# A change to a kernel

A Trainium2 kernel in raw Bass. Each change is traced through the code before it is run; then its result is given, and at the end why.

## The inputs

From the reference program:

~~~python
kernel_name = 'mk_early_fusion_d1_tok_img4096_r4_e81023'
~~~

The reference program's inputs, by name, type and shape:

~~~text
x: float32 [16, 128, 64, 2]
txt: float32 [16, 32, 1024]
L0_tok_log_dt: float32 [128]
L0_tok_B: float32 [128, 64, 2]
L0_tok_inv_A_real: float32 [128, 64]
L0_tok_A_imag: float32 [128, 64]
L0_attn_Wq: float32 [1024, 1024]
L0_attn_Wk: float32 [1024, 256]
L0_attn_Wv: float32 [1024, 256]
L0_attn_Wo: float32 [1024, 1024]
L0_ffn_weight: float32 [1024, 1024]
L0_ffn_bias: float32 [1024]
L0_ffn_gate_w: float32 [8, 1024]
L0_ffn_in_channel_scale: float32 [8, 1024]
L0_ffn_out_channel_scale: float32 [8, 1024]
~~~

## The kernel

This version passes the check below. Parts that the changes do not touch are left out, as marked.

~~~python
import concourse.bass as bass
from concourse import mybir
from contextlib import ExitStack
import numpy as np
F32 = mybir.dt.float32
F16 = mybir.dt.float16
BF16 = mybir.dt.bfloat16
I32 = mybir.dt.int32
ALU = mybir.AluOpType
ACT = mybir.ActivationFunctionType
AX = mybir.AxisListType
P = 128
HEADS = 128
CH = 16
MODES = 64
LEN = 1024
JL = 128
IH = LEN // JL
ROUND = 12582912.0
TURN = 6.283184
HC = 8
def s4d_block(nc, par_d, xr_d, xi_d, digit_d, phase_d, h_d):
    with ExitStack() as ctx:
        def sb(name, shape, dt=F32):
            return ctx.enter_context(nc.sbuf_tensor(name, shape, dt))
        def sem(name):
            return ctx.enter_context(nc.semaphore(name))
        par = sb("s4_par", [P, 5, HEADS])
        xr = sb("s4_xr", [P, HEADS, CH])
# ... lines 30 to 42 stand in the diff
        low = sb("s4_low", [P, HEADS, JL])
        whole = sb("s4_whole", [P, HC, JL])
        ang = sb("s4_ang", [P, 2, HC, JL])
        lowp = sb("s4_lowp", [P, 2, HC, JL])
        g1 = sb("s4_g1", [P, 2, HC, IH, CH])
        g2 = sb("s4_g2", [P, 2, HC, IH, CH])
        ptmp = g1[:, :, :, :, :].rearrange("p s h i c -> p (s h i c)").rearrange("p (a h i) -> p a h i", a=2, i=IH)
        pang = g2[:, :, :, :, :].rearrange("p s h i c -> p (s h i c)").rearrange("p (a h i) -> p a h i", a=2, i=IH)
        hall = sb("s4_hall", [P, IH * CH, HEADS])
        ps = [[ctx.enter_context(nc.psum_tensor(f"s4_ps{s}{b}", [P, 4, P], F32)) for b in range(2)] for s in range(2)]
        loaded, loaded_x = sem("s4_loaded"), sem("s4_loaded_x")
        chain = sem("s4_chain")
# ... lines 55 to 72 stand in the diff
            sp.dma_start(digit[:, :], digit_d).then_inc(loaded, 16)
# ... lines 74 to 85 stand in the diff
            def link(ins):
                done[0] += 1
                ins.then_inc(chain, 1)
# ... lines 89 to 96 stand in the diff
                link(v.scalar_tensor_tensor(a, b, -0.693145751953125, a, ALU.mult, ALU.add))
                link(v.scalar_tensor_tensor(a, b, -1.42860682030941723e-6, a, ALU.mult, ALU.add))
                link(v.tensor_scalar(c, a, 1.0 / 5040, None, ALU.mult))
                for k in (720, 120, 24, 6, 2, 1):
# ... lines 101 to 115 stand in the diff
            link(v.tensor_scalar(turns[:, :], t[3], -1.0, None, ALU.mult))
            def fraction(out, y, shift):
                link(v.tensor_scalar(out, y, shift, ROUND, ALU.add, ALU.add))
                return v.scalar_tensor_tensor(out, out, ROUND, y, ALU.subtract, ALU.subtract)
            fraction(t[4], turns[:, :], 0.0).then_inc(trig_in, 1)
            fraction(t[5], turns[:, :], 0.25).then_inc(trig_in, 1)
            link(v.tensor_tensor(ptmp[:, 0, :, :], turns[:, :].unsqueeze(2).broadcast_to([P, HEADS, IH]),
# ... lines 123 to 130 stand in the diff
            dve.wait_ge(trig_out, 2)
            zr, zi, br, bi = t[8], t[9], par[:, 3, :], par[:, 4, :]
            link(v.tensor_tensor(zr, ez[:, :], t[5], ALU.mult))
            link(v.tensor_tensor(zi, ez[:, :], t[4], ALU.mult))
            link(v.tensor_scalar(zr, zr, 1.0, None, ALU.subtract))
            link(v.tensor_tensor(t[0], br, zr, ALU.mult))
            link(v.tensor_tensor(t[1], bi, zi, ALU.mult))
            link(v.tensor_tensor(t[10], t[0], t[1], ALU.subtract))
            link(v.tensor_tensor(t[0], br, zi, ALU.mult))
# ... lines 140 to 149 stand in the diff
            dve.wait_ge(trig_out, 4)
            dve.wait_ge(expo_out, 1)
            fr = t[8].unsqueeze(2).broadcast_to([P, HEADS, IH])
            fi = t[9].unsqueeze(2).broadcast_to([P, HEADS, IH])
            psin, pcos = pang[:, 0, :, :], pang[:, 1, :, :]
            link(v.tensor_tensor(psin, psin, pamp[:, :, :], ALU.mult))
            link(v.tensor_tensor(pcos, pcos, pamp[:, :, :], ALU.mult))
            a, b = ptmp[:, 0, :, :], ptmp[:, 1, :, :]
            link(v.tensor_tensor(a, pcos, fr, ALU.mult))
            link(v.tensor_tensor(b, psin, fi, ALU.mult))
            link(v.tensor_tensor(y1[0:MODES, :, :], a[0:MODES], b[0:MODES], ALU.subtract))
            link(v.tensor_tensor(y2[MODES:P, :, :], b[MODES:P], a[MODES:P], ALU.subtract))
            link(v.tensor_tensor(a, pcos, fi, ALU.mult))
            link(v.tensor_tensor(b, psin, fr, ALU.mult))
            link(v.tensor_tensor(a, a, b, ALU.add))
            link(v.tensor_scalar(y2[0:MODES, :, :], a[0:MODES], -1.0, None, ALU.mult))
# ... lines 166 to 205 stand in the diff
        def _(act):
# ... lines 207 to 241 stand in the diff
EPS = 1e-5
XS = 32.0
SHIFT = 4096.0
QKB = 5
A0, A1, BT = slice(0, 128), slice(128, 256), slice(256, 320)
FRONT = ["mean1", "var1", *(f"qk{j}{ab}" for j in (4, 0, 1, 2, 3) for ab in "ab"), "v01", "v2", "maxT"]
USES = ("atA00 atA01 atA10 atA11 atB o0 o1 mean1 o2 o3 o4 var1 o5 o6 o7 qk4a qk4b mean2 qk0a qk0b qk1a qk1b var2 "
# ... lines 249 to 252 left out
assert len(USES) % BANKS == 0
# ... lines 254 to 267 left out
def rest(nc, D, h_d, out_d):
    with ExitStack() as ctx:
        def sb(name, shape, dt=F32):
            return ctx.enter_context(nc.sbuf_tensor(name, shape, dt))
        def sem(name):
            return ctx.enter_context(nc.semaphore(name))
        wqk = sb("wqk", [P, 2, KB, QKB * 256], F16)
        wv = sb("wv", [P, 2, KB, 256], F16)
        wo = sb("wo", [P, 2, KB, DIM], F16)
        wf = sb("wf", [P, KB, DIM], F16)
        wg = sb("wg", [P, 2, KB, EXPERTS], F16)
        experts = sb("experts", [4 * EXPERTS, 2, DIM], F16)
        inv = sb("inv", [P, 8])
        fac = sb("fac", [P, 8])
        bias = sb("bias", [P, KB])
# ... lines 283 to 290 left out
        consts = sb("consts", [P, 8])
        weights_block(nc, D, locals())
        pairs_block(nc, D, h_d, out_d, locals())
def weights_block(nc, D, W):
    with ExitStack() as ctx:
        def sb(name, shape, dt=F32):
            return ctx.enter_context(nc.sbuf_tensor(name, shape, dt))
# ... lines 298 to 304 stand in the diff
        mx = sb("wl_largest", [P, 8])
        mxa = sb("wl_largest_all", [P, 8])
        scale = sb("scale", [P, 8])
        ehi = sb("ehi", [4 * EXPERTS, 2, DIM], F16)
# ... lines 309 to 324 stand in the diff
            sp.dma_start(emask[:, :], D["masks"]).then_inc(ld_c, 16)
# ... lines 326 to 337 stand in the diff
        def _(act):
            def hi(dst, src, k):
# ... lines 340 to 355 stand in the diff
            done = [0]
            def link(ins):
                done[0] += 1
                ins.then_inc(chain, 1)
                dve.wait_ge(chain, done[0])
            def largest(k, src, rows=slice(0, P)):
                return v.tensor_reduce(mx[rows, k:k + 1], src, AX.XY if len(src.shape) > 2 else AX.X, ALU.max, apply_absolute_value=True)
            def scales(cols):
                link(v.tensor_scalar(mxa[:, cols], mxa[:, cols], 1e-30, 1e30, ALU.max, ALU.min))
                link(v.tensor_scalar(inv[:, cols].bitcast(I32), mxa[:, cols].bitcast(I32), 0x7F800000, None, ALU.bitwise_and))
                v.tensor_scalar(scale[:, cols].bitcast(I32), inv[:, cols].bitcast(I32), -1.0, float(254 << 23), ALU.mult, ALU.add).then_inc(sc_ready, 1)
# ... lines 367 to 389 stand in the diff
            v.tensor_copy(W["identb"][:, :], emask[:, 0:P])
            v.tensor_copy(W["avg"][:, :], emask[:, P:2 * P])
# ... lines 392 to 403 stand in the diff
            for e in range(2):
# ... lines 405 to 418 stand in the diff
            pass
def pairs_block(nc, D, h_d, out_d, W):
    with ExitStack() as ctx:
        def sb(name, shape, dt=F32):
            return ctx.enter_context(nc.sbuf_tensor(name, shape, dt))
        def sem(name):
            return ctx.enter_context(nc.semaphore(name))
        wqk, wv, wo, wf, wg, experts, fac, bias = (W[n] for n in ("wqk", "wv", "wo", "wf", "wg", "experts", "fac", "bias"))
# ... lines 427 to 441 left out
        vv = sb("vv", [P, 2, 3, NKV, HD + 1], F16)
        att = sb("att", [P, 10, NKV, HD])
# ... lines 444 to 452 left out
        g1 = sb("g1_", [P, 3, 1])
# ... lines 454 to 457 left out
        sa = [ctx.enter_context(nc.psum_tensor(f"sa{b}", [P, 512], F32)) for b in range(3)]
        po = ctx.enter_context(nc.psum_tensor("po", [P, 512], F32))
        h_loaded, res_loaded, stored = sem("h_loaded"), sem("res_loaded"), sem("stored")
        stacked = [sem(f"stacked{j}") for j in range(QKB)]
        rows_loaded = sem("rows_loaded")
        pj_full = [sem(f"pj_full{b}") for b in range(BANKS)]
        pj_free = [sem(f"pj_free{b}") for b in range(BANKS)]
        sa_full = [sem(f"sa_full{b}") for b in range(3)]
        sa_free = [sem(f"sa_free{b}") for b in range(3)]
        po_full, po_free = sem("po_full"), sem("po_free")
        dchain, achain = {"front": sem("dchain_front"), "back": sem("dchain_back")}, {i: sem(f"achain{i}") for i in (1, 2)}
        init = sem("init")
        sum_ready, squared, rough, norm_ready, hi_made, x_ready = (
            {i: sem(f"{name}{i}") for i in (1, 2)} for name in ("sum_ready", "squared", "rough", "norm_ready", "hi_made", "x_ready"))
        rot_ready, rot_hi, rope_ready = sem("rot_ready"), sem("rot_hi"), sem("rope_ready")
        v_hi, qb_ready = sem("v_hi"), sem("qb_ready")
        split_hi, split_ready = ([sem(f"{name}{r}") for r in range(3)] for name in ("split_hi", "split_ready"))
        split_used = [sem("split_used0"), sem("split_used1"), po_full]
        at_hi = sem("at_hi")
        gexp_in, gexp_out, rout_ready = sem("gexp_in"), sem("gexp_out"), sem("rout_ready")
        y_hi, y_ready = sem("y_hi"), sem("y_ready")
        f_done = sem("f_done")
# ... lines 480 to 489 left out
        def steps(eng, program):
            program(Step(-1, back=False))
            with eng.Fori(0, NPAIR - 1) as p:
                program(Step(p))
            program(Step(NPAIR - 1, front=False))
        BB = [slice(256, 288), slice(288, 320)]
        AB = [A0, A1]
        @block.sync
        def _(sp):
            def step(s):
                p, q = s.p, s.q
                if s.front and s.back:
                    sp.wait_ge(y_ready, KB * p + CREDIT)
                if s.front:
                    sp.dma_start(xc[:, :, 0:256], h_d[q, :, :, :, :].rearrange("j i b h -> j i (b h)")).then_inc(h_loaded, 16)
                    sp.dma_start(xc[:, :, 256:320], D["txt"][q, :, :, :]).then_inc(h_loaded, 16)
                if s.back:
                    sp.wait_ge(stored, 16 * p + CREDIT)
                    sp.dma_start(h2[:, :, 0:256], h_d[p, :, :, :, :].rearrange("j i b h -> j i (b h)")).then_inc(res_loaded, 16)
                    sp.dma_start(h2[:, :, 256:320], D["txt"][p, :, :, :]).then_inc(res_loaded, 16)
                if s.front:
                    for n, j in enumerate((4, 0, 1, 2, 3)):
                        sp.wait_ge(rope_ready, QKB * q + n + 1)
                        parts = (0, 1, 0) if j == 4 else (0, 0, 1)
                        for g, hl in enumerate(parts):
                            for ab in range(2):
                                r = 32 * g + 16 * ab
                                dst = ks[r:r + 16, :, :] if j == 4 else qs[r:r + 16, 8 * j:8 * j + 8, :]
                                sp.dma_start(dst, rt[:, n % 2, ab, hl, :]).then_inc(stacked[n], 16)
                    read(sp, "maxT", s)
                    for hl in range(2):
                        sp.dma_start(qs[96 + hl:97 + hl, :, 0:256], mt[:, hl, 0:256]).then_inc(rows_loaded, 16)
                        for b in range(2):
                            sp.dma_start(qs[96 + hl:97 + hl, :, BB[b]].rearrange("p (k h) q -> p k h q", h=4),
                                         mt[0:NKV, hl, 256 + 128 * b:384 + 128 * b].rearrange("p (h q) -> p h q", h=4)).then_inc(rows_loaded, 16)
                if s.back:
                    sp.wait_ge(f_done, KB * (p + 1))
                    sp.dma_start(out_d[p, :, :, :], h2[:, :, :]).then_inc(stored, 16)
            steps(sp, step)
            sp.wait_ge(stored, 16 * NPAIR + CREDIT)
        @block.tensor
        def _(pe):
# ... lines 532 to 536 left out
            def split_product(out, w_hi, w_lo, x, cols=slice(0, T)):
                for k in range(KB):
                    mm(out, w_hi(k), x[:, 0, k, cols], start=(k == 0), stop=False)
                    mm(out, w_hi(k), x[:, 1, k, cols], start=False, stop=False)
                    last = mm(out, w_lo(k), x[:, 0, k, cols], start=False, stop=(k == KB - 1))
                return last
# ... lines 543 to 547 left out
            def step(s):
                p, q = s.p, s.q
                def scores(kv):
                    for b in range(2):
                        pe.wait_ge(sa_free[b], 16 * p + 8 + kv + CREDIT)
                        s_ = sa[b][:, :].rearrange("p (h q) -> p h q", h=4)
                        mm(s_, identb[:, :], maskK[:, 0:P].unsqueeze(1).broadcast_to([P, 4, P]), start=True, stop=False, skip_group_check=True)
                        mm(s_, ks[0:98, kv, AB[b]], qs[0:98, 4 * kv:4 * kv + 4, AB[b]],
# ... lines 556 to 560 left out
                    s_ = sa[2][:, 256:512].rearrange("p (b h q) -> p b h q", b=2, h=4)
                    mm(s_, identb[:, :], maskK[:, P:].rearrange("p (b q) -> p b q", b=2).unsqueeze(2).broadcast_to([P, 2, 4, 32]),
                       start=True, stop=False, skip_group_check=True)
                    mm(s_, ks[0:98, kv, 192:320], qs[0:98, 4 * kv:4 * kv + 4, BT].rearrange("p h (b q) -> p b h q", b=2),
                       start=False, stop=True, skip_group_check=True).then_inc(sa_full[2], 1)
                def values(kv):
                    pe.wait_ge(po_free, NKV * p + kv + CREDIT)
                    o = po[:, 0:330].rearrange("p (n d) -> p n d", n=10)
                    def weighted(n, terms):
                        for i, (sl, c, t) in enumerate(terms):
                            c = slice(c, c + 128)
                            mm(o[:, n, :], ph[:, 0, sl, c], vv[:, 0, t, kv, :], start=(i == 0), stop=False)
                            mm(o[:, n, :], ph[:, 0, sl, c], vv[:, 1, t, kv, :], start=False, stop=False)
                            last = mm(o[:, n, :], ph[:, 1, sl, c], vv[:, 0, t, kv, :], start=False, stop=(i == len(terms) - 1))
                        return last
                    for b in range(2):
                        pe.wait_ge(split_ready[b], NKV * p + kv + 1)
                        for h in range(4):
                            last = weighted(4 * b + h, [(b, 128 * h, b)])
                        last.then_inc(split_used[b], 1)
                    pe.wait_ge(split_ready[2], NKV * p + kv + 1)
                    for b in range(2):
                        last = weighted(8 + b, [(2, 128 * b, b), (2, 256 + 128 * b, 2)])
                    last.then_inc(po_full, 1)
                def attention():
# ... lines 586 to 592 left out
                    for kh in range(2):
                        for b in range(2):
                            ps, f = bank(f"atA{kh}{b}", s)
                            for h in range(4):
                                last = nc.tensor.transpose(ps[:, 128 * h:128 * h + 128], att[:, 4 * b + h, 4 * kh:4 * kh + 4, :].rearrange("p k d -> p (k d)"), ident[:, :])
                            last.then_inc(f, 1)
                    ps, f = bank("atB", s)
                    for kh in range(2):
                        for b in range(2):
                            last = nc.tensor.transpose(ps[:, 256 * kh + 128 * b:256 * kh + 128 * b + 128], att[:, 8 + b, 4 * kh:4 * kh + 4, :].rearrange("p k d -> p (k d)"), ident[:, :])
                    last.then_inc(f, 1)
                    read(pe, "atB", s)
                def o_product(m):
                    ps, f = bank(f"o{m}", s)
                    c = slice(128 * m, 128 * m + 128)
                    split_product(ps[:, 0:T], lambda k: wo[:, 0, k, c], lambda k: wo[:, 1, k, c], x2).then_inc(f, 1)
                def qk_product(j):
                    for a in range(2):
                        ps, f = bank(f"qk{j}{'ab'[a]}", s)
                        c = slice(256 * j + 128 * a, 256 * j + 128 * a + 128)
                        split_product(ps[:, 0:T], lambda k: wqk[:, 0, k, c], lambda k: wqk[:, 1, k, c], x1).then_inc(f, 1)
                def v_product(t):
# ... lines 615 to 618 left out
                    cols = (A0, A1, slice(192, 320))[t]
                    o = ps[:, 256 * (t % 2):256 * (t % 2) + 256]
                    for k in range(KB):
                        mm(o, x1[:, 0, k, cols], wv[:, 0, k, :], start=(k == 0), stop=False)
                        mm(o, x1[:, 0, k, cols], wv[:, 1, k, :], start=False, stop=False)
                        last = mm(o, x1[:, 1, k, cols], wv[:, 0, k, :], start=False, stop=(k == KB - 1))
                    if t >= 1:
                        last.then_inc(f, 1)
                def maxima_scores(kv):
# ... lines 628 to 632 left out
                    for b in range(2):
# ... lines 634 to 636 left out
                        for h in range(4):
                            last = mm(s[:, h, :], qs[0:96, 4 * kv + h, AB[b]], ks[0:96, kv, AB[b]], start=False, stop=(h == 3), skip_group_check=True)
                        last.then_inc(sa_full[b], 1)
# ... lines 640 to 642 left out
                    for b in range(2):
                        texts = qb[0:96, b, 4 * kv:4 * kv + 4, :].rearrange("p h q -> p (h q)")
                        mm(s[:, b, 0:128], texts, ks[0:96, kv, AB[b]], start=True, stop=False, skip_group_check=True)
                        last = mm(s[:, b, 128:160], texts, ks[0:96, kv, BB[b]], start=False, stop=(b == 1), skip_group_check=True)
                    last.then_inc(sa_full[2], 1)
                def maxima_by_head():
# ... lines 649 to 653 left out
                    for b in range(2):
                        last = nc.tensor.transpose(ps[0:NKV, 256 + 128 * b:384 + 128 * b], mxb[:, b, :], ident[:, :])
                    last.then_inc(f, 1)
                def gate_logits():
                    pe.wait_ge(x_ready[2], p + 1)
                    ps, f = bank("gate", s)
                    for t, cols in enumerate((A0, A1, BT)):
                        n = 64 if t == 2 else P
                        o = ps[0:n, 8 * t:8 * t + 8]
                        for k in range(KB):
                            mm(o, x2[:, 0, k, cols], wg[:, 0, k, :], start=(k == 0), stop=False)
                            mm(o, x2[:, 0, k, cols], wg[:, 1, k, :], start=False, stop=False)
                            last = mm(o, x2[:, 1, k, cols], wg[:, 0, k, :], start=False, stop=(k == KB - 1))
                    last.then_inc(f, 1)
                def routing_by_expert():
# ... lines 669 to 671 left out
                    for t, cols in enumerate((A0, A1, BT)):
                        n = 64 if t == 2 else P
                        last = nc.tensor.transpose(pt[:, cols], rr[0:n, t, :, :].rearrange("p a e -> p (a e)"), ident16[0:n, 0:n])
                    last.then_inc(f, 1)
                    read(pe, "routT", s)
                def in_scale(m):
                    ps, f = bank(f"in{m}", s)
                    mm(ps[:, 0:T], experts[:, 0, 128 * m:128 * m + 128], rT[:, :], start=True, stop=True).then_inc(f, 1)
                def ffn_product(m):
                    c = slice(128 * m, 128 * m + 128)
                    ps, f = bank(f"os{m}", s)
                    mm(ps[:, 0:T], experts[:, 1, c], rT[:, :], start=True, stop=True).then_inc(f, 1)
                    ps, f = bank(f"f{m}", s)
                    if m == 0:
                        pe.wait_ge(y_ready, KB * (p + 1) + CREDIT)
                    for k in range(KB):
                        mm(ps[:, 0:T], wf[:, k, c], x2[:, 0, k, :], start=(k == 0), stop=False)
                        last = mm(ps[:, 0:T], wf[:, k, c], x2[:, 1, k, :], start=False, stop=(k == KB - 1))
                    last.then_inc(f, 1)
# ... lines 691 to 740 left out
        def _(act):
            A = nc.scalar.activation
            nc.scalar.preload_act_table_set("natural_log_exp_and_others")
            def step(s):
# ... lines 745 to 748 left out
                def rough_rstd(i, pair):
                    ps = full(act, f"var{i}", s)
                    A(rstd[:, :], ps[:, 0:T], ACT.Ln, bias=consts[:, 0:1]).then_inc(achain[i], 1)
                    act.wait_ge(achain[i], pair + 1)
                    A(rstd[:, :], rstd[:, :], ACT.Exp, scale=-0.5).then_inc(rough[i], 1)
# ... lines 754 to 763 left out
                def v_high(t):
                    ps = full(act, "v01" if t < 2 else "v2", s)
                    A(vv[:, 0, t, :, 0:HD], ps[:, 256 * (t % 2):256 * (t % 2) + 256].rearrange("p (k d) -> p k d", k=NKV),
                      ACT.Copy, scale=1.0 / XS).then_inc(v_hi, 1)
# ... lines 768 to 770 left out
                def attention():
                    for kv in range(NKV):
                        for r in range(3):
# ... lines 774 to 776 left out
                            A(pf[:, r, :], sa[r][:, :], ACT.Exp, scale=fac[:, 0:1]).then_inc(sa_free[r], 1)
# ... lines 778 to 807 left out
                if s.back:
                    act.wait_ge(gexp_in, p + 1)
                    A(gl[:, :, :], gl[:, :, :], ACT.Exp, scale=fac[:, 2:3]).then_inc(gexp_out, 1)
# ... lines 811 to 820 left out
                if s.back:
                    for m in range(KB):
# ... lines 823 to 825 left out
                        A(os_[:, m % 2, :], ps[:, 0:T], ACT.Copy, scale=fac[:, 3:4]).then_inc(free(f"os{m}"), 1)
            steps(act, step)
        @block.gpsimd
        def _(pool):
            g = nc.gpsimd
            for s in (*pj_free, *sa_free, po_free, stored, y_ready, *stacked):
                pool.sem_inc(s, CREDIT)
# ... lines 833 to 835 left out
            g.memset(vv[:, 0, :, :, HD:HD + 1], 1.0).then_inc(init, 1)
            with pool.Fori(0, NPAIR) as p:
                for kv in range(NKV):
                    pool.wait_ge(split_hi[2], NKV * p + kv + 1)
                    g.tensor_tensor(ph[:, 1, 2, :], pf[:, 2, :], ph[:, 0, 2, :], ALU.subtract).then_inc(split_ready[2], 1)
        @block.vector
        def _(dve):
# ... lines 843 to 845 left out
            def step(s):
                p, q = s.p, s.q
                n_own = {"front": 0, "back": 0}
                def own(part, ins):
                    n_own[part] += 1
                    ins.then_inc(dchain[part], 1)
# ... lines 852 to 871 left out
                def low(i, pair, x, dst):
# ... lines 873 to 894 left out
                def v_low(t):
                    ps = full(dve, "v01" if t < 2 else "v2", s)
                    dve.wait_ge(v_hi, 3 * q + (2 if t < 2 else 3))
                    lo = v.scalar_tensor_tensor(vv[:, 1, t, :, 0:HD], ps[:, 256 * (t % 2):256 * (t % 2) + 256].rearrange("p (k d) -> p k d", k=NKV),
# ... lines 899 to 907 left out
                def maxima_split():
# ... lines 909 to 912 left out
                    for rows, cols in areas:
                        lo = v.scalar_tensor_tensor(mt[0:rows, 1, cols], ps[0:rows, cols], -1.0 / SHIFT, mt[0:rows, 0, cols], ALU.mult, ALU.subtract)
# ... lines 915 to 920 left out
                def attention():
# ... lines 922 to 939 left out
                    for kh in range(2):
                        lo = v.tensor_tensor(x2[:, 1, 4 * kh:4 * kh + 4, BT].rearrange("p h (b q) -> p b h q", b=2),
# ... lines 942 to 1046 left out
def fusion_kernel(nc, D, out_d):
    h_d = nc.dram_tensor("tok_result", (NPAIR, P, IH, 2, HEADS), F32, kind="Internal").ap()
    s4d_block(nc, D["par"], D["xr"], D["xi"], D["digit"], D["phase"], h_d)
    rest(nc, D, h_d, out_d)
def kernel(x, txt, L0_tok_log_dt, L0_tok_B, L0_tok_inv_A_real, L0_tok_A_imag, L0_attn_Wq, L0_attn_Wk, L0_attn_Wv,
# ... lines 1052 to 1056 left out
    def blocks(w, rows=None):
# ... lines 1058 to 1061 left out
    wq, wk, wv, wo, wf, wb, wg, ics, ocs = (np.asarray(a) for a in (
        L0_attn_Wq, L0_attn_Wk, L0_attn_Wv, L0_attn_Wo, L0_ffn_weight, L0_ffn_bias, L0_ffn_gate_w,
        L0_ffn_in_channel_scale, L0_ffn_out_channel_scale))
    arrays = {}
    arrays["par"] = np.stack([np.tile(log_dt, (P, 1)), twice(inv_a.T), twice(a_im.T), twice(B[..., 0].T), twice(B[..., 1].T)], 1)
# ... lines 1067 to 1070 left out
    cols = ((8 * j + h) * HD + 2 * i + a).reshape(-1)
# ... lines 1072 to 1080 left out
    arrays["digit"] = np.tile(np.concatenate([np.arange(JL), JL * np.arange(IH)]).astype(np.float32), (P, 1))
    phase = np.zeros((P, 4), np.float32)
# ... lines 1083 to 1086 left out
    ang = np.repeat(inv_freq, 8)[:, None] * pos[None]
# ... lines 1088 to 1102 left out
    feed, D = {}, {}
# ... lines 1104 to 1106 left out
        D[name] = nc.dram_tensor(f"in_{name}", value.shape, F32, kind="ExternalInput").ap()
# ... lines 1108 to 1114 left out
~~~

## The check

Each version is built for the chip and then run in the instruction-level simulator with its race detector on. The run must end, and the outputs must be finite and agree with the reference within bounds. A version can fail by a data race, a semaphore race, a deadlock, NaN or inf, wrong values, a read of memory that it has not written, or a refusal by the build. The simulator fills memory that was never written with NaN and refuses most reads of bytes that still belong to an earlier tile. The race detector takes semaphore waits and drains, with what follows from them, as order. Queue order serves between TensorE's matmuls and transposes, except in the row-tile case below; on another engine it does not order a compute instruction's write after an earlier compute instruction's read, whatever the distance. It also counts as data races, when nothing orders them, two engines on one PSUM bank and 32-partition quadrant, reads included; two matmuls from different row tiles of one tiling mode into one bank and quadrant; and two Pool instructions in which different Q7 cores both read or both write the same 16 partitions, the cores being counted from each operand's start partition. A wait on an engine's compute instruction covers its earlier compute instructions. Most reads of SBUF or PSUM bytes last written under another tensor's name are refused, padding included.

## Change 1, to the kernel above

~~~diff
--- before.py
+++ after.py
@@ -30,13 +30,13 @@
         xi = sb("s4_xi", [P, HEADS, CH])
         digit = sb("s4_digit", [P, JL + IH])
         phase = sb("s4_phase", [P, 4])
-        dt_ = sb("s4_dt", [P, HEADS])
-        ea = sb("s4_ea", [P, HEADS])
+        dtea = sb("s4_dtea", [P, 2, HEADS])
+        dt_, ea = dtea[:, 0, :], dtea[:, 1, :]
         decay = sb("s4_decay", [P, HEADS])
         turns = sb("s4_turns", [P, HEADS])
         ez = sb("s4_ez", [P, HEADS])
         small = sb("s4_small", [P, 12, HEADS])
-        smalli = sb("s4_smalli", [P, HEADS], I32)
+        smalli = sb("s4_smalli", [P, 2, HEADS], I32)
         pamp = sb("s4_pamp", [P, HEADS, IH])
         y1 = sb("s4_y1", [P, HEADS, IH])
         y2 = sb("s4_y2", [P, HEADS, IH])
@@ -55,18 +55,14 @@
         expo_in, expo_out = sem("s4_expo_in"), sem("s4_expo_out")
         low_amp = sem("s4_low_amp")
         trig_in, trig_out = sem("s4_trig_in"), sem("s4_trig_out")
-        chunk_step = sem("s4_chunk_step")
-        y_ready = sem("s4_y_ready")
-        ang_in, ang_out = sem("s4_ang_in"), sem("s4_ang_out")
-        gi_ready = sem("s4_gi_ready")
-        ps_full = [[sem(f"s4_ps_full{s}{b}") for b in range(2)] for s in range(2)]
-        ops_free = [ps_full[s][1] for s in range(2)]
-        copied = [sem("s4_copied_vector"), sem("s4_copied_scalar")]
+        y_ready, low_product = sem("s4_y_ready"), sem("s4_low_product")
+        whole_ready, ang_rounded, ang_in, ang_out = sem("s4_whole_ready"), sem("s4_ang_rounded"), sem("s4_ang_in"), sem("s4_ang_out")
+        gr_ready, gi_ready, g_ready, low_ready = sem("s4_gr_ready"), sem("s4_gi_ready"), sem("s4_g_ready"), sem("s4_low_ready")
+        multiplied, copied = sem("s4_multiplied"), sem("s4_copied")
         stored = sem("s4_stored")
         block = ctx.enter_context(nc.Block())
         NCHUNK = HEADS // HC
-        def copy_out(copy, q, s, b):
-            copy(hall[:, :, bass.ds(q * HC + 4 * b, 4)], ps[s][b][:, :, :].rearrange("p h c -> p c h")).then_inc(copied[b], 1)
+        FREE = 2
         @block.sync
         def _(sp):
             sp.dma_start(par[:, :, :], par_d).then_inc(loaded, 16)
@@ -74,12 +70,13 @@
             sp.dma_start(phase[:, :], phase_d).then_inc(loaded, 16)
             sp.dma_start(xr[:, :, :], xr_d).then_inc(loaded_x, 16)
             sp.dma_start(xi[:, :, :], xi_d).then_inc(loaded_x, 16)
-            sp.wait_ge(copied[0], NCHUNK + 1)
-            sp.wait_ge(copied[1], NCHUNK + 1)
-            for pr in range(CH // 2):
-                for b in range(2):
-                    sp.dma_start(h_d[pr, :, :, b, :], hall[:, 2 * pr + b:IH * CH:CH, :]).then_inc(stored, 16)
-            sp.wait_ge(stored, 16 * CH)
+            for half in range(2):
+                sp.wait_ge(copied, NCHUNK // 2 * (half + 1) + FREE)
+                heads = slice(HEADS // 2 * half, HEADS // 2 * (half + 1))
+                for pr in range(CH // 2):
+                    for b in range(2):
+                        sp.dma_start(h_d[pr, :, :, b, heads], hall[:, 2 * pr + b:IH * CH:CH, heads]).then_inc(stored, 16)
+            sp.wait_ge(stored, 2 * 16 * CH)
         @block.vector
         def _(dve):
             done = [0]
@@ -89,8 +86,8 @@
                 dve.wait_ge(chain, done[0])
             v = nc.vector
             t = [small[:, k, :] for k in range(12)]
-            def exact_exp(out, x):
-                a, b, c = t[0], t[1], t[2]
+            def exact_exp(out, x, n):
+                a, b, c = (small[:, n * k:n * k + n, :] for k in range(3))
                 link(v.tensor_scalar(a, x, 88.0, -87.0, ALU.min, ALU.max))
                 link(v.tensor_scalar(b, a, 1.4426950408889634, ROUND, ALU.mult, ALU.add))
                 link(v.tensor_scalar(b, b, ROUND, None, ALU.subtract))
@@ -101,15 +98,14 @@
                     link(v.scalar_tensor_tensor(c, c, 1.0 / k, a, ALU.add, ALU.mult))
                 link(v.tensor_scalar(c, c, 1.0, None, ALU.add))
                 link(v.tensor_scalar(b, b, 127.0, 8388608.0, ALU.add, ALU.mult))
-                link(v.tensor_copy(smalli[:, :], b))
-                link(v.tensor_tensor(out, c, smalli[:, :].bitcast(F32), ALU.mult))
+                link(v.tensor_copy(smalli[:, 0:n, :], b))
+                link(v.tensor_tensor(out, c, smalli[:, 0:n, :].bitcast(F32), ALU.mult))
             dve.wait_ge(loaded, 48)
-            exact_exp(dt_[:, :], par[:, 0, :])
-            exact_exp(ea[:, :], par[:, 1, :])
-            link(v.scalar_tensor_tensor(decay[:, :], ea[:, :], -1.0, dt_[:, :], ALU.mult, ALU.mult))
+            exact_exp(dtea[:, :, :], par[:, 0:2, :], 2)
+            link(v.scalar_tensor_tensor(decay[:, :], ea, -1.0, dt_, ALU.mult, ALU.mult))
             v.tensor_tensor(pamp[:, :, :], decay[:, :].unsqueeze(2).broadcast_to([P, HEADS, IH]),
                             digit[:, JL:].unsqueeze(1).broadcast_to([P, HEADS, IH]), ALU.mult).then_inc(expo_in, 1)
-            link(v.tensor_tensor(turns[:, :], par[:, 2, :], dt_[:, :], ALU.mult))
+            link(v.tensor_tensor(turns[:, :], par[:, 2, :], dt_, ALU.mult))
             link(v.tensor_scalar(turns[:, :], turns[:, :], float(1 / (2 * np.pi)), None, ALU.mult))
             link(v.tensor_scalar(t[3], turns[:, :], ROUND, None, ALU.add))
             link(v.scalar_tensor_tensor(t[3], t[3], ROUND, turns[:, :], ALU.subtract, ALU.subtract))
@@ -123,8 +119,8 @@
                                  digit[:, JL:].unsqueeze(1).broadcast_to([P, HEADS, IH]), ALU.mult))
             fraction(pang[:, 0, :, :], ptmp[:, 0, :, :], 0.0).then_inc(trig_in, 1)
             fraction(pang[:, 1, :, :], ptmp[:, 0, :, :], 0.25).then_inc(trig_in, 1)
-            exact_exp(ez[:, :], decay[:, :])
-            link(v.tensor_tensor(t[6], ea[:, :], ea[:, :], ALU.mult))
+            exact_exp(ez[:, :].unsqueeze(1), decay[:, :].unsqueeze(1), 1)
+            link(v.tensor_tensor(t[6], ea, ea, ALU.mult))
             link(v.tensor_tensor(t[7], par[:, 2, :], par[:, 2, :], ALU.mult))
             link(v.tensor_tensor(t[6], t[6], t[7], ALU.add))
             link(v.reciprocal(t[6], t[6]))
@@ -140,10 +136,10 @@
             link(v.tensor_tensor(t[1], bi, zr, ALU.mult))
             link(v.tensor_tensor(t[11], t[0], t[1], ALU.add))
             link(v.tensor_tensor(t[0], t[11], par[:, 2, :], ALU.mult))
-            link(v.tensor_tensor(t[1], t[10], ea[:, :], ALU.mult))
+            link(v.tensor_tensor(t[1], t[10], ea, ALU.mult))
             link(v.tensor_tensor(t[0], t[0], t[1], ALU.subtract))
             link(v.scalar_tensor_tensor(t[8], t[0], 2.0, t[6], ALU.mult, ALU.mult))
-            link(v.tensor_tensor(t[0], t[11], ea[:, :], ALU.mult))
+            link(v.tensor_tensor(t[0], t[11], ea, ALU.mult))
             link(v.tensor_tensor(t[1], t[10], par[:, 2, :], ALU.mult))
             link(v.tensor_tensor(t[0], t[0], t[1], ALU.add))
             link(v.scalar_tensor_tensor(t[9], t[0], -2.0, t[6], ALU.mult, ALU.mult))
@@ -166,40 +162,48 @@
             v.tensor_scalar(y1[MODES:P, :, :], a[MODES:P], -1.0, None, ALU.mult).then_inc(y_ready, 1)
             dve.wait_ge(y_ready, 1)
             dve.wait_ge(loaded_x, 32)
-            with dve.Fori(0, NCHUNK // 2) as it:
-                steps = [0]
-                def step(ins):
-                    steps[0] += 1
-                    ins.then_inc(chunk_step, 1)
-                    dve.wait_ge(chunk_step, 10 * it + steps[0])
+            def angle(q, s):
+                dve.wait_ge(whole_ready, q + 1)
+                dve.wait_ge(low_ready, q + 1)
+                v.tensor_scalar(ang[:, s], whole[:, :, :], phase[:, 0:1], ROUND, ALU.add, ALU.add).then_inc(ang_rounded, 1)
+                dve.wait_ge(ang_rounded, q + 1)
+                v.scalar_tensor_tensor(ang[:, s], ang[:, s], ROUND, whole[:, :, :], ALU.subtract, ALU.subtract).then_inc(ang_in, 1)
+            def operands(q, s):
+                hs = bass.ds(q * HC, HC)
+                dve.wait_ge(multiplied, q + 1)
+                v.tensor_tensor(g1[:, s], xr[:, hs, :].unsqueeze(2).broadcast_to([P, HC, IH, CH]),
+                                y1[:, hs, :].unsqueeze(3).broadcast_to([P, HC, IH, CH]), ALU.mult).then_inc(gr_ready, 1)
+                dve.wait_ge(gr_ready, q + 1)
+                dve.wait_ge(gi_ready, q + 1)
+                v.tensor_tensor(g1[:, s], g1[:, s], g2[:, s], ALU.add).then_inc(g_ready, 1)
+                dve.wait_ge(ang_out, q + 1)
+                v.tensor_tensor(lowp[:, s], low[:, hs, :], ang[:, s], ALU.mult).then_inc(low_ready, 1)
+            angle(0, 0)
+            with dve.Fori(0, NCHUNK // 2 - 1) as it:
                 for s in range(2):
-                    q = 2 * it + s
-                    hs = bass.ds(q * HC, HC)
-                    step(v.tensor_tensor(whole[:, :, :], turns[:, hs].unsqueeze(2).broadcast_to([P, HC, JL]),
-                                         digit[:, 0:JL].unsqueeze(1).broadcast_to([P, HC, JL]), ALU.mult))
-                    step(v.tensor_scalar(ang[:, s], whole[:, :, :], phase[:, 0:1], ROUND, ALU.add, ALU.add))
-                    v.scalar_tensor_tensor(ang[:, s], ang[:, s], ROUND, whole[:, :, :], ALU.subtract, ALU.subtract).then_inc(ang_in, 1)
-                    dve.wait_ge(ops_free[s], it + 1)
-                    step(v.tensor_tensor(g1[:, s], xr[:, hs, :].unsqueeze(2).broadcast_to([P, HC, IH, CH]),
-                                         y1[:, hs, :].unsqueeze(3).broadcast_to([P, HC, IH, CH]), ALU.mult))
-                    dve.wait_ge(gi_ready, q + 1)
-                    step(v.tensor_tensor(g1[:, s], g1[:, s], g2[:, s], ALU.add))
-                    dve.wait_ge(ang_out, q + 1)
-                    step(v.tensor_tensor(lowp[:, s], low[:, hs, :], ang[:, s], ALU.mult))
-                    dve.wait_ge(ps_full[s][0], it + 1)
-                    copy_out(v.tensor_copy, q, s, 0)
-                assert steps[0] == 10
+                    angle(2 * it + s + 1, 1 - s)
+                    operands(2 * it + s, s)
+            angle(NCHUNK - 1, 1)
+            for s in range(2):
+                operands(NCHUNK - 2 + s, s)
         @block.gpsimd
         def _(pool):
-            for s in (*ops_free, *copied):
-                pool.sem_inc(s, 1)
+            for s in (ang_in, g_ready, low_ready, multiplied, copied):
+                pool.sem_inc(s, FREE)
+            pool.wait_ge(expo_in, 1)
+            half = slice(HEADS // 2, HEADS)
+            nc.gpsimd.tensor_tensor(low[:, half, :], decay[:, half].unsqueeze(2).broadcast_to([P, HEADS // 2, JL]),
+                                    digit[:, 0:JL].unsqueeze(1).broadcast_to([P, HEADS // 2, JL]), ALU.mult).then_inc(low_product, 1)
             pool.wait_ge(y_ready, 1)
             pool.wait_ge(loaded_x, 32)
             with pool.Fori(0, NCHUNK // 2) as it:
                 for s in range(2):
                     q = 2 * it + s
                     hs = bass.ds(q * HC, HC)
-                    pool.wait_ge(ops_free[s], it + 1)
+                    pool.wait_ge(ang_in, q + FREE)
+                    nc.gpsimd.tensor_tensor(whole[:, :, :], turns[:, hs].unsqueeze(2).broadcast_to([P, HC, JL]),
+                                            digit[:, 0:JL].unsqueeze(1).broadcast_to([P, HC, JL]), ALU.mult).then_inc(whole_ready, 1)
+                    pool.wait_ge(g_ready, q + 1)
                     nc.gpsimd.tensor_tensor(g2[:, s], xi[:, hs, :].unsqueeze(2).broadcast_to([P, HC, IH, CH]),
                                             y2[:, hs, :].unsqueeze(3).broadcast_to([P, HC, IH, CH]), ALU.mult).then_inc(gi_ready, 1)
         @block.scalar
@@ -207,35 +211,48 @@
             s_ = nc.scalar
             act.wait_ge(expo_in, 1)
             s_.activation(pamp[:, :, :], pamp[:, :, :], ACT.Exp).then_inc(expo_out, 1)
-            with act.Fori(0, HEADS // 4) as it:
-                for k in range(4):
-                    s_.activation(low[:, bass.ds(4 * it + k, 1), :], digit[:, 0:JL].unsqueeze(1), ACT.Exp,
-                                  scale=decay[:, bass.ds(4 * it + k, 1)]).then_inc(low_amp, 1)
+            def low_amplitudes(first, heads):
+                with act.Fori(first // 4, (first + heads) // 4) as it:
+                    for k in range(4):
+                        s_.activation(low[:, bass.ds(4 * it + k, 1), :], digit[:, 0:JL].unsqueeze(1), ACT.Exp,
+                                      scale=decay[:, bass.ds(4 * it + k, 1)]).then_inc(low_amp, 1)
+            low_amplitudes(0, HEADS // 4)
             act.wait_ge(trig_in, 4)
             for k, tile in enumerate((small[:, 4, :], small[:, 5, :], pang[:, 0, :, :], pang[:, 1, :, :])):
                 if k % 2:
                     s_.activation(tile, tile, ACT.Sin, scale=-TURN, bias=phase[:, 3:4]).then_inc(trig_out, 1)
                 else:
                     s_.activation(tile, tile, ACT.Sin, scale=-TURN).then_inc(trig_out, 1)
-            with act.Fori(0, NCHUNK // 2) as it:
+            low_amplitudes(HEADS // 4, HEADS // 4)
+            act.wait_ge(low_product, 1)
+            s_.activation(low[:, HEADS // 2:, :], low[:, HEADS // 2:, :], ACT.Exp).then_inc(low_amp, 1)
+            def sines(q, s):
+                act.wait_ge(ang_in, q + 1 + FREE)
+                s_.activation(ang[:, s], ang[:, s], ACT.Sin, scale=-TURN, bias=phase[:, 1:2]).then_inc(ang_out, 1)
+            def copy_out(q, s):
+                act.wait_ge(multiplied, q + 1 + FREE)
+                for b in range(2):
+                    last = s_.copy(hall[:, :, bass.ds(q * HC + 4 * b, 4)], ps[s][b][:, :, :].rearrange("p h c -> p c h"))
+                last.then_inc(copied, 1)
+            sines(0, 0)
+            with act.Fori(0, NCHUNK // 2 - 1) as it:
                 for s in range(2):
-                    q = 2 * it + s
-                    act.wait_ge(ang_in, q + 1)
-                    s_.activation(ang[:, s], ang[:, s], ACT.Sin, scale=-TURN, bias=phase[:, 1:2]).then_inc(ang_out, 1)
-                    act.wait_ge(ps_full[s][1], it + 2)
-                    copy_out(s_.copy, q, s, 1)
+                    sines(2 * it + s + 1, 1 - s)
+                    copy_out(2 * it + s, s)
+            sines(NCHUNK - 1, 1)
+            for s in range(2):
+                copy_out(NCHUNK - 2 + s, s)
         @block.tensor
         def _(pe):
             with pe.Fori(0, NCHUNK // 2) as it:
                 for s in range(2):
                     q = 2 * it + s
-                    pe.wait_ge(chunk_step, 10 * it + 5 * s + 5)
-                    for b in range(2):
-                        pe.wait_ge(copied[b], q + 1)
-                        for k in range(4):
-                            last = nc.tensor.matmul(ps[s][b][:, k, :], lowp[:, s, 4 * b + k, :],
-                                                    g1[:, s, 4 * b + k].rearrange("p i c -> p (i c)"), start=True, stop=True)
-                        last.then_inc(ps_full[s][b], 1)
+                    pe.wait_ge(low_ready, q + 1 + FREE)
+                    pe.wait_ge(copied, q + 1)
+                    for k in range(HC):
+                        last = nc.tensor.matmul(ps[s][k // 4][:, k % 4, :], lowp[:, s, k, :],
+                                                g1[:, s, k].rearrange("p i c -> p (i c)"), start=True, stop=True)
+                    last.then_inc(multiplied, 1)
 DIM, T, NPAIR, KB = 1024, 320, 8, 8
 NQ, NKV, HD = 32, 8, 32
 EXPERTS = 8
@@ -298,7 +315,8 @@
         def sem(name):
             return ctx.enter_context(nc.semaphore(name))
         raw = sb("raw", [P, KB, 1024])
-        raw2 = sb("raw2", [P, KB, 1024])
+        rawkv = sb("rawkv", [P, KB, 512])
+        rawo = sb("rawo", [P, KB, 1024])
         rawg = sb("rawg", [P, KB, EXPERTS])
         rawe = sb("rawe", [4 * EXPERTS, 2, DIM])
         emask = sb("emask", [P, 4 * P + 32 + 64])
@@ -309,16 +327,18 @@
         elo = sb("elo", [4 * EXPERTS, 2, DIM], F16)
         wqk, wv, wo, wf, wg, experts, inv, fac = (W[n] for n in ("wqk", "wv", "wo", "wf", "wg", "experts", "inv", "fac"))
         consts = W["consts"]
-        ld_c, ld_a, ld_b, ld_e = sem("wl_const"), sem("wl_raw"), sem("wl_raw2"), sem("wl_experts")
+        ld_c, ld_q, ld_kv, ld_o, ld_f, ld_e = (sem(f"wl_{name}") for name in ("const", "wq", "wkv", "wo", "wf", "experts"))
+        mxq = sb("wl_largest_q", [P, 2])
         chain, mx_ready, all_ready = sem("wl_chain"), sem("wl_mx"), sem("wl_all")
         sc_ready, hi_ready, lo_ready, sign_ready = sem("wl_scale"), sem("wl_hi"), sem("wl_lo"), sem("wl_sign")
         block = ctx.enter_context(nc.Block())
-        raw_t = {"q": (raw, 1024), "k": (raw2, 256), "v": (raw2, 256), "o": (raw, 1024)}
         @block.sync
         def _(sp):
-            sp.dma_start(raw[:, :, :], D["wq"]).then_inc(ld_a, 16)
-            sp.dma_start(raw2[:, :, 0:256], D["wk"]).then_inc(ld_b, 16)
-            sp.dma_start(raw2[:, :, 256:512], D["wv"]).then_inc(ld_b, 16)
+            for half in range(2):
+                blocks = slice(KB // 2 * half, KB // 2 * (half + 1))
+                sp.dma_start(raw[:, blocks, :], D["wq"][:, blocks, :]).then_inc(ld_q, 16)
+            sp.dma_start(rawkv[:, :, 0:256], D["wk"]).then_inc(ld_kv, 16)
+            sp.dma_start(rawkv[:, :, 256:512], D["wv"]).then_inc(ld_kv, 16)
             sp.dma_start(rawg[:, :, :], D["wg"]).then_inc(ld_e, 16)
             sp.dma_start(rawe[:, :, :], D["we"]).then_inc(ld_e, 16)
             sp.dma_start(consts[:, :], D["consts"]).then_inc(ld_e, 16)
@@ -326,12 +346,12 @@
             sp.dma_start(W["cosT"][:, :], D["cos"]).then_inc(ld_c, 16)
             sp.dma_start(W["sinT"][:, :], D["sin"]).then_inc(ld_c, 16)
             sp.dma_start(W["bias"][:, :], D["bias"]).then_inc(ld_c, 16)
-            sp.wait_ge(lo_ready, 3)
-            sp.dma_start(raw[:, :, :], D["wo"]).then_inc(ld_a, 16)
-            sp.dma_start(raw2[:, :, :], D["wf"]).then_inc(ld_b, 16)
+            sp.dma_start(rawo[:, :, :], D["wo"]).then_inc(ld_o, 16)
+            sp.wait_ge(lo_ready, 1)
+            sp.dma_start(raw[:, :, :], D["wf"]).then_inc(ld_f, 16)
         @block.gpsimd
         def _(pool):
-            for n, cols in ((1, slice(0, 3)), (2, slice(4, 7)), (3, slice(3, 4))):
+            for n, cols in ((1, slice(0, 1)), (2, slice(1, 3)), (3, slice(4, 7)), (4, slice(3, 4))):
                 pool.wait_ge(mx_ready, n)
                 nc.gpsimd.partition_all_reduce(mxa[:, cols], mx[:, cols], P, bass.bass_isa.ReduceOp.max).then_inc(all_ready, 1)
         @block.scalar
@@ -340,16 +360,17 @@
                 nc.scalar.activation(dst, src, ACT.Copy, scale=scale[:, k:k + 1]).then_inc(hi_ready, 1)
             act.wait_ge(sc_ready, 1)
             hi(wqk[:, 0, :, 0:1024], raw[:, :, :], 0)
-            hi(wqk[:, 0, :, 1024:1280], raw2[:, :, 0:256], 1)
-            hi(wv[:, 0], raw2[:, :, 256:512], 2)
             act.wait_ge(sc_ready, 2)
+            hi(wqk[:, 0, :, 1024:1280], rawkv[:, :, 0:256], 1)
+            hi(wv[:, 0], rawkv[:, :, 256:512], 2)
+            act.wait_ge(sc_ready, 3)
             hi(wg[:, 0], rawg[:, :, :], 4)
             for e in range(2):
                 nc.scalar.activation(ehi[:, e], rawe[:, e], ACT.Copy, scale=scale[0:32, 5 + e:6 + e]).then_inc(hi_ready, 1)
-            act.wait_ge(ld_b, 48)
-            nc.scalar.activation(wf[:, :, :], raw2[:, :, :], ACT.Sign).then_inc(sign_ready, 1)
-            act.wait_ge(sc_ready, 3)
-            hi(wo[:, 0], raw[:, :, :], 3)
+            act.wait_ge(sc_ready, 4)
+            hi(wo[:, 0], rawo[:, :, :], 3)
+            act.wait_ge(ld_f, 16)
+            nc.scalar.activation(wf[:, :, :], raw[:, :, :], ACT.Sign).then_inc(sign_ready, 1)
         @block.vector
         def _(dve):
             v = nc.vector
@@ -367,23 +388,21 @@
             def lo(dst, src, hi_, k, rows=slice(0, P)):
                 return v.scalar_tensor_tensor(dst, src, scale[rows, k:k + 1], hi_, ALU.mult, ALU.subtract)
             link(v.memset(mx[:, :], 0.0))
-            dve.wait_ge(ld_a, 16)
-            link(largest(0, raw[:, :, :]))
-            dve.wait_ge(ld_b, 32)
-            link(largest(1, raw2[:, :, 0:256]))
-            largest(2, raw2[:, :, 256:512]).then_inc(mx_ready, 1)
+            for half in range(2):
+                dve.wait_ge(ld_q, 16 * (half + 1))
+                link(v.tensor_reduce(mxq[:, half:half + 1], raw[:, KB // 2 * half:KB // 2 * (half + 1), :], AX.XY, ALU.max, apply_absolute_value=True))
+            v.tensor_reduce(mx[:, 0:1], mxq[:, :], AX.X, ALU.max).then_inc(mx_ready, 1)
+            dve.wait_ge(ld_kv, 32)
+            link(largest(1, rawkv[:, :, 0:256]))
+            largest(2, rawkv[:, :, 256:512]).then_inc(mx_ready, 1)
+            dve.wait_ge(all_ready, 1)
+            scales(slice(0, 1))
+            dve.wait_ge(all_ready, 2)
+            scales(slice(1, 3))
             dve.wait_ge(ld_e, 48)
             link(largest(4, rawg[:, :, :]))
             link(largest(5, rawe[:, 0], slice(0, 32)))
             largest(6, rawe[:, 1], slice(0, 32)).then_inc(mx_ready, 1)
-            dve.wait_ge(all_ready, 1)
-            scales(slice(0, 3))
-            dve.wait_ge(all_ready, 2)
-            scales(slice(4, 7))
-            dve.wait_ge(sc_ready, 2)
-            link(v.tensor_scalar(fac[:, 0:1], inv[:, 0:1], inv[:, 1:2], float(HD ** -0.5), ALU.mult, ALU.mult))
-            link(v.tensor_scalar(fac[:, 2:3], inv[:, 4:5], 1.0 / XS, None, ALU.mult))
-            link(v.tensor_scalar(fac[:, 3:4], inv[:, 5:6], inv[:, 6:7], 1.0 / XS, ALU.mult, ALU.mult))
             dve.wait_ge(ld_c, 64)
             v.tensor_copy(W["ident"][:, :], emask[:, 0:P])
             v.tensor_copy(W["ident16"][:, :], emask[:, 0:P])
@@ -392,12 +411,24 @@
             v.tensor_copy(W["maskA"][:, :], emask[:, 2 * P:3 * P])
             v.tensor_copy(W["maskB"][:, :], emask[:, 3 * P:3 * P + 32])
             v.tensor_copy(W["maskK"][:, :], emask[:, 3 * P + 32:])
+            dve.wait_ge(all_ready, 3)
+            scales(slice(4, 7))
+            dve.wait_ge(sc_ready, 3)
+            link(v.tensor_scalar(fac[:, 0:1], inv[:, 0:1], inv[:, 1:2], float(HD ** -0.5), ALU.mult, ALU.mult))
+            link(v.tensor_scalar(fac[:, 2:3], inv[:, 4:5], 1.0 / XS, None, ALU.mult))
+            link(v.tensor_scalar(fac[:, 3:4], inv[:, 5:6], inv[:, 6:7], 1.0 / XS, ALU.mult, ALU.mult))
             dve.wait_ge(hi_ready, 1)
             lo(wqk[:, 1, :, 0:1024], raw[:, :, :], wqk[:, 0, :, 0:1024], 0).then_inc(lo_ready, 1)
+            dve.wait_ge(ld_o, 16)
+            largest(3, rawo[:, :, :]).then_inc(mx_ready, 1)
             dve.wait_ge(hi_ready, 2)
-            lo(wqk[:, 1, :, 1024:1280], raw2[:, :, 0:256], wqk[:, 0, :, 1024:1280], 1).then_inc(lo_ready, 1)
+            lo(wqk[:, 1, :, 1024:1280], rawkv[:, :, 0:256], wqk[:, 0, :, 1024:1280], 1).then_inc(lo_ready, 1)
+            dve.wait_ge(all_ready, 4)
+            scales(slice(3, 4))
             dve.wait_ge(hi_ready, 3)
-            lo(wv[:, 1], raw2[:, :, 256:512], wv[:, 0], 2).then_inc(lo_ready, 1)
+            lo(wv[:, 1], rawkv[:, :, 256:512], wv[:, 0], 2).then_inc(lo_ready, 1)
+            dve.wait_ge(sc_ready, 4)
+            link(v.tensor_scalar(fac[:, 1:2], inv[:, 2:3], inv[:, 3:4], None, ALU.mult))
             dve.wait_ge(hi_ready, 4)
             link(lo(wg[:, 1], rawg[:, :, :], wg[:, 0], 4))
             dve.wait_ge(hi_ready, 6)
@@ -405,14 +436,8 @@
                 link(lo(elo[:, e], rawe[:, e], ehi[:, e], 5 + e, slice(0, 32)))
             link(v.tensor_scalar(elo[:, :, :], elo[:, :, :], consts[0:32, 2:3], None, ALU.mult))
             link(v.scalar_tensor_tensor(experts[:, :, :], ehi[:, :, :], consts[0:32, 1:2], elo[:, :, :], ALU.mult, ALU.add))
-            dve.wait_ge(ld_a, 32)
-            largest(3, raw[:, :, :]).then_inc(mx_ready, 1)
-            dve.wait_ge(all_ready, 3)
-            scales(slice(3, 4))
-            dve.wait_ge(sc_ready, 3)
-            link(v.tensor_scalar(fac[:, 1:2], inv[:, 2:3], inv[:, 3:4], None, ALU.mult))
             dve.wait_ge(hi_ready, 7)
-            link(lo(wo[:, 1], raw[:, :, :], wo[:, 0], 3))
+            link(lo(wo[:, 1], rawo[:, :, :], wo[:, 0], 3))
             dve.wait_ge(sign_ready, 1)
         @block.tensor
         def _(pe):
~~~

### Trace

1. The diff, hunk by hunk.
- s4 tensors: `dt_` and `ea` become slices of `dtea` [P,2,128]; `smalli` grows to [P,2,128].
- s4 semaphores: `chunk_step`, `ps_full` and `ops_free` go; `low_product`, `whole_ready`, `ang_rounded`, `gr_ready`, `g_ready`, `low_ready`, `multiplied` and one `copied` come, with `FREE = 2`.
- sync: `hall` is stored in two halves of 64 heads.
- vector: `exact_exp` takes n; the chunk loop is split into `angle` and `operands`, one chunk ahead.
- gpsimd: makes `low` for heads 64..127 as a product, and `whole` for each chunk.
- scalar: `low` heads 0..31, 32..63, then one in-place Exp; all copies out of PSUM.
- tensor: one increment per chunk of eight matmuls.
- weights_block: `raw2` becomes `rawkv` and `rawo`; `wq` loads as two DMAs on `ld_q`; `mxq` is new; scales come in four groups; `wf` goes through `raw`.

2. Space in s4, in bytes: par 2560, xr and xi 16384, digit 544, phase 16, dtea 1024, decay, turns and ez 1536, small 6144, smalli 1024, pamp, y1 and y2 12288, low 65536, whole 4096, ang 8192, lowp 8192, g1 and g2 16384, hall 65536. The sum is 209456, under about 212,800 by about 3,300, which leaves room for padding. It fits.

3. Does `exact_exp` with n=2 overwrite live data? a, b, c are small rows 0:2, 2:4, 4:6. `t[3]` to `t[5]` are first written later, each step is linked, and with n=1 rows 0, 1, 2 leave the sine rows 4 and 5 alone. `smalli[:, 0:n]` is written before its bitcast read. Closed.

4. `low`: Pool waits `expo_in` 1, after the linked write of `decay` and the load of `digit`. It writes heads 64..127. Scalar loops 0..7 cover heads 0..31 and 8..15 cover heads 32..63; the last Exp waits `low_product` 1. VectorE reads `low` behind `ang_out`, which a later ScalarE instruction raises. The heads are all written, and ordered.

5. Chunk counters, q=0. Pool adds 2 to five semaphores. `whole` waits `ang_in` 2; `angle(0)` waits `whole_ready` 1 and `low_ready` 1, and raises `ang_in` to 3. `sines(0)` waits 3. `operands(0)` waits `multiplied` 1, `gr_ready` 1, `gi_ready` 1, `ang_out` 1, and raises `low_ready` to 3; PE waits 3 and `copied` 1, and raises `multiplied` to 3; `copy_out(0)` waits 3. Could an engine's increment stand in for Pool's? `whole_ready` 1 follows Pool's increments and precedes every VectorE increment of these, so the credits come first.

6. q=2, slot 0 again. `whole` waits `ang_in` 4, so `angle(1)` has read it. `g2[:, 0]` waits `g_ready` 3, so `operands(0)` has added. `angle(2)` waits `low_ready` 3, so the product from `ang[:, 0]` is done. `g1[:, 0]` waits `multiplied` 3. PE waits `copied` 3, so the PSUM banks of slot 0 were read out. Each reuse has its wait.

7. Last trip: it=6 gives `angle(13, 1)`, `operands(12, 0)`, `angle(14, 0)`, `operands(13, 1)`; the tail does angle 15 in slot 1 with `low_ready` 16 = 2 + 14. Then operands 14 and 15. Pool reaches `whole` 15 once `g_ready` allows g2(14), value 15 after operands(12). No cycle forms.

8. Store of `hall`: `copied` 8+2=10 means chunks 0..7, heads 0..63; 18 means all. ScalarE then writes heads 64 and up while the first half is stored, in other bytes. 32 DMAs give 512, equal to 2·16·16. The aliases of g1 and g2 (`ptmp`, `pang`) end at `y_ready`, which Pool and VectorE both await. Closed.

9. weights_block space: `rawkv` 16384, `rawo` 32768 and `mxq` 8 replace 32768. The printed tensors sum to about 203900; the widths of the masks and tables in lines 283 to 290 are left out, so the total cannot be formed. `emask` suggests a few KiB. Nothing printed shows an overflow.

10. Load of `wq`. SP issues, with no wait between, `sp.dma_start(raw[:, blocks, :], D["wq"][:, blocks, :]).then_inc(ld_q, 16)` twice. VectorE runs `dve.wait_ge(ld_q, 16 * (half + 1))`: 16 on the first trip, then the reduce of `raw[:, 0:4, :]`. Which increments can bring `ld_q` to 16? Under the Trainium skill's "DMA: Bandwidth & Descriptors", a DMA's 16 comes as single steps from engines that finish independently, and with two DMAs in flight on one semaphore a wait for the first one's count can be filled by early completions of the second. For instance 13 steps of the first and 3 of the second make 16 while three engines' share of blocks 0..3 has not landed.

11. Could something separate the two? Both are on the SP queue, but the same page says completion is not FIFO per issuing engine. The only later wait in SP is `lo_ready` 1, after both. The old form had one DMA before `ld_a` 16, and its second one came only after `lo_ready` 3. Only `ld_q` is awaited at a part. The wait at 16 is open to either DMA's increments.

12. Rest of weights_block. `hi_ready` order: q 1, k 2, v 3, gate 4, experts 5 and 6, o 7, matching the waits of `lo`. `raw` is reloaded with `wf` after `lo_ready` 1, which follows `hi_ready` 1 and the reductions, and ScalarE waits `ld_f` 16 of a single DMA. `mx_ready` 1..4 pairs with Pool's column groups 0, 1:3, 4:7, 3. `fac` 0 needs inv 0 and 1, both linked before; `fac` 1 needs inv 2 and 3, after `sc_ready` 4. `rawo` has its own semaphore. No cycle and no unwritten read.

13. Weighing. The s4 pipeline closes everywhere, and the unseen space total gives no finding. The fault is in the code on every run: `ld_q` at 16 can be met by increments of two unordered DMAs. The read of `raw` blocks 0..3 before they land is its consequence, but the ambiguous wait itself comes first, so the forecast is a semaphore race.

Verdict before the run: it fails with a semaphore race (chance of passing: 8 in 100).

### Result

The version failed with a semaphore race.

~~~text
SemaphoreRace: DVE (I-719) waits for semaphore $122 wl_wq >= 16, which can be met by SP (I-675) (incremented it to 16) and also by SP (I-676) (incremented it to 32): on hardware the wait may pass after either.
~~~

## Trying a fix

Steps 10 and 11 found this. In the message, `$122 wl_wq` is `ld_q`, the DVE wait for 16 is the first trip's, and SP's I-675 and I-676 are the two halves of `wq`, counted to 16 and 32. Each half needs its own semaphore, awaited in full.

~~~diff
--- before.py
+++ after.py
@@ -328,5 +328,6 @@
         wqk, wv, wo, wf, wg, experts, inv, fac = (W[n] for n in ("wqk", "wv", "wo", "wf", "wg", "experts", "inv", "fac"))
         consts = W["consts"]
-        ld_c, ld_q, ld_kv, ld_o, ld_f, ld_e = (sem(f"wl_{name}") for name in ("const", "wq", "wkv", "wo", "wf", "experts"))
+        ld_c, ld_kv, ld_o, ld_f, ld_e = (sem(f"wl_{name}") for name in ("const", "wkv", "wo", "wf", "experts"))
+        ld_q = [sem(f"wl_wq{half}") for half in range(2)]
         mxq = sb("wl_largest_q", [P, 2])
         chain, mx_ready, all_ready = sem("wl_chain"), sem("wl_mx"), sem("wl_all")
@@ -337,5 +338,5 @@
             for half in range(2):
                 blocks = slice(KB // 2 * half, KB // 2 * (half + 1))
-                sp.dma_start(raw[:, blocks, :], D["wq"][:, blocks, :]).then_inc(ld_q, 16)
+                sp.dma_start(raw[:, blocks, :], D["wq"][:, blocks, :]).then_inc(ld_q[half], 16)
             sp.dma_start(rawkv[:, :, 0:256], D["wk"]).then_inc(ld_kv, 16)
             sp.dma_start(rawkv[:, :, 256:512], D["wv"]).then_inc(ld_kv, 16)
@@ -390,5 +391,5 @@
             link(v.memset(mx[:, :], 0.0))
             for half in range(2):
-                dve.wait_ge(ld_q, 16 * (half + 1))
+                dve.wait_ge(ld_q[half], 16)
                 link(v.tensor_reduce(mxq[:, half:half + 1], raw[:, KB // 2 * half:KB // 2 * (half + 1), :], AX.XY, ALU.max, apply_absolute_value=True))
             v.tensor_reduce(mx[:, 0:1], mxq[:, :], AX.X, ALU.max).then_inc(mx_ready, 1)
~~~

Each wait for 16 now counts one DMA only, and VectorE still passes both before the reduction that leads to the first scale, so ScalarE's read of all of `raw` stays ordered. One more semaphore is taken, a small risk. The larger one is a fault that the first message hid, in the new chunk pipeline, in the space total with left-out lines, or in the weights order; the trace found none. Chance of passing: 77 in 100.

The patched version passed the check.

The pass confirms that two semaphores, each awaited at its own 16, close the fault. It proves nothing for a chip, on which the patched version was not run. The patch cures the fault and keeps the split load: VectorE can still reduce the first half while the second is in flight. It gives up no overlap and costs one more semaphore. The printed code shows no other wait at a partial count of DMAs in flight together.

## Why change 1 failed

The deciding rule is in the Trainium skill's "DMA: Bandwidth & Descriptors": the engines of a DMA finish independently and each adds its own step, so steps of a second transfer in flight can fill the count meant for the first. Before the change, `ld_a` had one DMA ahead of its wait for 16, and the next was issued only after `sp.wait_ge(lo_ready, 3)`.

A chip would be exposed as well: the same page reports stale partitions on trn2 from this kind of sharing, so `mxq[:, 0:1]` could be a maximum over bytes not yet landed (not run).

The trace in hindsight. Steps 10 and 11 decided it, and they hold. Recounted: 209456 bytes in the s4 block, about 3,300 below about 212,800; `copied` at 10 and 18; 32 stores giving 512; `low_ready` 16 before angle 15; about 203900 printed bytes in `weights_block`. Step 9 rested partly on left-out widths. The pass of the patched version, which keeps the same tensors, settles that space doubt and, for the checker, the counters of steps 5 to 7.

To carry over. When several DMAs can be in flight together, as when one load is split so that work can start on the first piece, check whether they share a semaphore and whether any wait asks for less than the total of those in flight. Such a partial count can be met by the later transfer.
